# A change to a kernel

A Trainium2 kernel in raw Bass. Each change is traced through the code before it is run; then its result is given, and at the end why.

## The inputs

From the reference program:

~~~python
kernel_name = 'mk_vit_tower_cls_d2_tok_img768_r4_f303fc'
~~~

The reference program's inputs, by name, type and shape:

~~~text
x: float32 [64, 3, 84, 84]
cls_tok: float32 [1, 1, 192]
L0_tok_stem_w: float32 [96, 3, 4, 4]
L0_tok_stem_b: float32 [96]
L0_tok_bn1_g: float32 [96]
L0_tok_bn1_b: float32 [96]
L0_tok_bn1_m: float32 [96]
L0_tok_bn1_v: float32 [96]
L0_tok_off_w: float32 [32, 96, 4, 4]
L0_tok_off_b: float32 [32]
L0_tok_dcn_w: float32 [192, 96, 4, 4]
L0_tok_dcn_b: float32 [192]
L0_tok_bn2_g: float32 [192]
L0_tok_bn2_b: float32 [192]
L0_tok_bn2_m: float32 [192]
L0_tok_bn2_v: float32 [192]
L0_attn_qkv_weight: float32 [576, 192]
L0_attn_proj_weight: float32 [192, 192]
L0_ffn_w1: float32 [768, 192]
L0_ffn_b1: float32 [768]
L0_ffn_alpha_w1: float32 [768]
L0_ffn_alpha_a1: float32 [192]
L0_ffn_w2: float32 [192, 768]
L0_ffn_b2: float32 [192]
L0_ffn_alpha_w2: float32 [192]
L0_ffn_alpha_a2: float32 [768]
L1_attn_qkv_w: float32 [576, 192]
L1_attn_qkv_b: float32 [576]
L1_attn_out_w: float32 [192, 192]
L1_attn_out_b: float32 [192]
L1_attn_rel_pos_emb: float32 [33, 16]
L1_ffn_Ws: float32 [192, 8]
L1_ffn_bs: float32 [8]
L1_ffn_W1: float32 [8, 192, 768]
L1_ffn_b1: float32 [8, 768]
L1_ffn_W2: float32 [8, 768, 192]
L1_ffn_b2: float32 [8, 192]
~~~

## The kernel

This version passes the check below. Parts that the changes do not touch are left out, as marked.

~~~python
import numpy as np
import concourse.bass as bass
from concourse import mybir
from contextlib import ExitStack
F32 = mybir.dt.float32
BF16 = mybir.dt.bfloat16
U32 = mybir.dt.uint32
I32 = mybir.dt.int32
ALU = mybir.AluOpType
ACT = mybir.ActivationFunctionType
AX = mybir.AxisListType
B, CIN, IMG = 64, 3, 84
# ... lines 13 to 16 left out
POS = G2 * G2
TOK = POS + 1
TAPS = KP * KP
C1, D = 96, 192
IPT = 4
NT = B // IPT
TT = IPT * TOK
TP = IPT * POS
# ... lines 25 to 27 left out
H, DH = 12, 16
KC = 96
FF, FM = 768, 6
# ... lines 31 to 36 stand in the diff
def view(ap, dims, off=0, whole=False):
    return bass.AP(ap.tensor, ap.offset + off, ([] if whole else [list(ap.ap[0])]) + [list(d) for d in dims])
def build(nc, io, out, debug_stage=None):
    ctx = ExitStack()
    with ctx:
        def sb(name, shape, dt=F32, scope=ctx):
            return scope.enter_context(nc.sbuf_tensor(name, shape, dt))
        def sem(name):
            return ctx.enter_context(nc.semaphore(name))
# ... lines 46 to 53 stand in the diff
        mask = sb("mask", [TT, IPT])
        sel = sb("sel", [TT, TOK])
        wq1 = sb("wq1", [KC, 2, FF], BF16)
# ... lines 57 to 63 left out
        identb = sb("identb", [128, 128], BF16)
        tri = sb("tri", [TT, 2, TT])
        rev = sb("rev", [TT, E])
# ... lines 67 to 73 stand in the diff
        iota21 = sb("iota21", [TP, G1], scope=tk)
        base = sb("base", [TP, 2 * TAPS], scope=tk)
        off_bias = sb("off_bias", [TP, 2 * TAPS], scope=tk)
        posbase = sb("posbase", [TP, 2 * TAPS], scope=tk)
# ... lines 78 to 94 left out
        raw1 = sb("raw1", [KC, 2, FF], scope=tk)
# ... lines 96 to 106 left out
        samp = sb("samp", [C1, TAPS, IPT, TOK], scope=tk)
        dleak = sb("dleak", [TT, D], scope=tk)
        dmax = sb("dmax", [TT, D], scope=tk)
        tk.close()
# ... lines 111 to 116 stand in the diff
        mv = a2("mv", [TT, 2])
        rstd = a2("rstd", [TT, 1])
        xn = a2("xn", [TT, D])
        xT = a2("xT", [KC + 1, 2, TT])
        hvar = a2("hvar", [TT, 2 * H])
        hroot = a2("hroot", [TT, 2 * H])
        hwork = a2("hwork", [TT, 2 * H])
        wmean = sb("wmean", [KC + 1, 2, 2 * H], scope=blk)
# ... lines 125 to 132 left out
        rden = sb("rden", [D // 3, 3, TT], scope=blk)
        oT0 = a2("oT0", [D // 3, 3, TT])
        se = a2("se", [TT, 2, H // 2 * (TOK + NREL)])
        rel = a2("rel", [TT, H, TOK])
        sc = a2("sc", [TT, H, TOK])
        smax = a2("smax", [TT, H])
        prob = a2("prob", [TT, H, TOK])
        rsum = a2("rsum", [TT, H])
# ... lines 141 to 174 stand in the diff
        start = sb("start", [TT, E])
        slotw = sb("slotw", [TT, NT, E])
        slotf = sb("slotf", [TT, NT])
        slot = sb("slot", [TT, NT], U32)
# ... lines 179 to 190 stand in the diff
        bn_pow = sem("bn_pow")
        fold = sem("fold")
        par_ready = sem("par_ready")
        stem_ready = sem("stem_ready")
        leak_ready = sem("leak_ready")
        hpix_ready = sem("hpix_ready")
        tr_ready = sem("tr_ready")
        tr_evac = sem("tr_evac")
        ones_ready = sem("ones_ready")
        off_ready = sem("off_ready")
        off_evac = sem("off_evac")
        offT_ready = sem("offT_ready")
        pxy_ready = sem("pxy_ready")
        dist_ready = sem("dist_ready")
        abs_ready = sem("abs_ready")
        tent_ready = sem("tent_ready")
        wmap_ready = sem("wmap_ready")
        samp_ready = sem("samp_ready")
        samp_evac = sem("samp_evac")
        dcn_ready = sem("dcn_ready")
        dleak_ready = sem("dleak_ready")
        dmax_ready = sem("dmax_ready")
        h0_ready = sem("h0_ready")
        out_done = sem("out_done")
        names = ("quant_in kcp_ready ke_ready blk_const hr_ready exp1_ready wc wt_in moe_in ms_small attn_par quant_pool quant_dve ln_raw ln_stat ln_eps ln_rstd ln_norm xT_tr xT_evac "
                 "qk_ready v_ready v_evac sq_ready hv_ready "
                 "qx_ready kx_ready qT_tr kT_ready qT_evac s_ready se_ready sr_ready smax_ready sc_ready "
# ... lines 218 to 231 stand in the diff
        off_ps = bank[6][:2 * TAPS, 0:TP]
        qk_ps, xT_ps = bank[1][:TT, 0:2 * D], bank[2][:KC, D:D + 2 * TT]
# ... lines 234 to 237 left out
        small = [(ident, "ident"), (iota21, "iota21"), (base, "base"), (off_bias, "off_b"), (notcls, "notcls"),
                 (wstem, "stem_rows"), (woff, "off_w"), (wdcn, "dcn_w")]
# ... lines 240 to 246 stand in the diff
        late = [(bmask, "bmask")]
# ... lines 248 to 262 stand in the diff
            return isinstance(t, int) and t < n
        def pipelined(eng, body):
            for t in range(-4, 2):
                body(t, t % 2)
            with eng.Fori(2, NT - 5, 2) as t0:
                for u in range(2):
                    body(t0 + u, u)
# ... lines 270 to 272 left out
        def load_x(eng, t, u):
            for r in range(2):
                eng.dma_start(xcol[u][64 * r + 1:64 * r + 49, :, :], io["xcol"][bass.ds(t, 1), r, :, :, :]).then_inc(x_in[u], 16)
        @block.sync
        def _(sp):
            load_x(sp, 0, 0)
            for dst, name in small:
                src = io[name]
                if name == "off_b":
                    src = bass.AP(src.tensor, src.offset, [[0, TP], [1, 2 * TAPS]])
                sp.dma_start(dst[:], src).then_inc(par_in, 16)
            sp.dma_start(bn1[:], bass.AP(io["bn1"].tensor, 0, [[0, 64 + 49], [1, 4 * C1]])).then_inc(par_in, 16)
            sp.dma_start(bn2[:], bass.AP(io["bn2"].tensor, 0, [[0, C1], [1, 5 * D]])).then_inc(par_in, 16)
            load_x(sp, 1, 1)
            sp.wait_ge(pool_const, 1)
            for i in range(IPT):
                sp.dma_start(clsmat[TOK * i:TOK * i + 1, :], io["cls"]).then_inc(par_in, 16)
            for dst, name in quant:
                sp.dma_start(dst[:], bcast(name, dst)).then_inc(S["quant_in"], 16)
            sp.wait_ge(stem_ready, IPT)
            load_x(sp, 2, 0)
            with sp.Fori(1, NT - 3, 2) as t1:
                for u in (1, 0):
                    t = t1 + (1 - u)
                    sp.wait_ge(stem_ready, IPT * t + IPT)
                    load_x(sp, t + 2, u)
            sp.wait_ge(stem_ready, IPT * (NT - 3) + IPT)
# ... lines 300 to 307 stand in the diff
            for u in range(2):
                sp.dma_start(ke[u][:, :, TOK:], io["rel_emb"]).then_inc(S["attn_par"], 16)
            for dst, name in ((w1, "e_w1"), (w2, "e_w2"), (eb2, "e_b2")):
                sp.dma_start(dst[:], io[name]).then_inc(S["moe_in"], 16)
            with sp.Fori(0, NT - 1, 2) as t0:
                for u in range(2):
                    t = t0 + u
                    sp.wait_ge(S["se_ready"], t + 1)
                    sp.dma_start(view(scr[bass.ds(t, 1), :], [[H * NREL, TT], [NREL, H], [1, NREL]], whole=True),
                                 view(se[u][:], [[TOK + NREL, H], [1, NREL]], TOK)).then_inc(qr_out[u], 16)
                    sp.wait_ge(qr_out[u], 8 * t0 + 16)
                    for i in range(IPT):
                        sp.dma_start(rel[u][TOK * i:TOK * i + TOK, :, :],
# ... lines 321 to 342 stand in the diff
            g.memset(clsmat[:], 0.0).then_inc(pool_const, 1)
            g.memset(eps[:], EPS).then_inc(pool_const, 1)
            g.memset(mhalf[:], -0.5).then_inc(pool_const, 1)
# ... lines 346 to 349 left out
            c = S["quant_pool"]
            for n, (raw, al, q) in enumerate(((raw1, view(alw1[:], [[0, 2], [1, FF]]), wq1),
                                              (raw2, view(alw2[:], [[0, FM], [1, D]]), wq2))):
                g.tensor_tensor(raw[:], raw[:], al, ALU.mult).then_inc(c, 1)
                pool.wait_ge(c, 4 * n + 1)
                g.tensor_scalar(raw[:], raw[:], -8.0, 7.0, ALU.max, ALU.min).then_inc(c, 1)
                pool.wait_ge(c, 4 * n + 2)
# ... lines 357 to 365 stand in the diff
                g.tensor_tensor(rst[u][:], mvt[u][:, 1:2], eps[:TT, 0:1], ALU.add).then_inc(S["ln_eps"], 1)
                pool.wait_ge(S["ln_eps"], n)
                g.tensor_tensor(rst[u][:], rst[u][:], mhalf[:TT, 0:1], ALU.pow).then_inc(S["ln_rstd"], 1)
            pool.wait_ge(h0_ready, NT)
# ... lines 370 to 376 stand in the diff
                    for u in range(2):
                        ln_root(2 * l, t0 + u, u, mv, rstd)
                    if l == 0:
                        for u in range(2):
                            n = t0 + u + 1
                            pool.wait_ge(S["hv_ready"], n)
                            g.tensor_tensor(hvar[u][:], hvar[u][:], epsdh[:], ALU.add).then_inc(S["hv_eps"], 1)
                            pool.wait_ge(S["hv_eps"], n)
                            g.tensor_tensor(hvar[u][:], hvar[u][:], mhalf[:TT, 0:2 * H], ALU.pow).then_inc(S["hrstd_ready"], 1)
                            pool.wait_ge(S["hrstd_ready"], n)
                            g.tensor_tensor(qmask[u][:], view(hvar[u][:], [[1, 2 * H], [0, IPT]]),
                                            view(maskdh[:], [[0, 2 * H], [1, IPT]]), ALU.mult).then_inc(S["qmask_ready"], 1)
                    for u in range(2):
# ... lines 390 to 394 left out
                        g.tensor_tensor(kx[u], view(cen[u][:, H, :], [[DH, H], [0, IPT], [1, DH]]),
                                        view(m[:, H, :], [[IPT, H], [1, IPT], [0, DH]]), ALU.mult).then_inc(S["kx_ready"], 1)
# ... lines 397 to 403 left out
            def spread_keys(t, u):
                pool.wait_ge(S["kcp_ready"], t + 1)
                g.tensor_tensor(kx[u], view(kcp[u][:], [[DH, H], [0, IPT], [1, DH]]),
                                view(bmask[:], [[IPT, H], [1, IPT], [0, DH]]), ALU.mult).then_inc(S["kx_ready"], 1)
            def roots1(t, u):
                if has(t + 4):
                    ln_root(2, t + 4, u, mv, rstd)
                if has(t + 3):
# ... lines 412 to 435 stand in the diff
            def stem(t, u, c, first=False):
                if c == 0:
# ... lines 438 to 460 left out
            def turn_offsets(t):
                pe.wait_ge(off_evac, t + 1)
                mm(offT_ps, offsb[:], ident[:2 * TAPS, :2 * TAPS], start=True, stop=True).then_inc(offT_ready, 1)
# ... lines 464 to 478 left out
            def tile(t, u, nxt):
# ... lines 480 to 512 left out
                mm(dcn_ps, notcls[:], shift2[:], start=False, stop=True).then_inc(dcn_ready, 1)
# ... lines 514 to 525 left out
            with pe.Fori(1, NT - 1, 2) as t:
                for u in (1, 0):
                    tile(t + (1 - u), u, True)
            tile(NT - 1, 1, False)
# ... lines 530 to 536 stand in the diff
                    pe.wait_ge(S["v_evac"], NT + t - 1)
                elif not before(t, 2):
                    pe.wait_ge(S["qT_evac"], t - 1)
                for c in range(2):
                    m = tr(xT_ps[:, c * TT:(c + 1) * TT], xn[u][:, c * KC:(c + 1) * KC], ident[:TT, :TT])
                m.then_inc(S["xT_tr"], 1)
# ... lines 543 to 556 left out
            def turn_qk0(t, u):
# ... lines 558 to 560 left out
                for c in range(2 * H // 4):
                    dst = bank[0][:, c * TT:(c + 1) * TT] if c < 4 else bank[2][:, (c - 4) * TT + 0:(c - 3) * TT]
                    m = tr(dst, view(qkp[u][:, 4 * c, :], [[1, 128]]), ident[:TT, :TT])
                m.then_inc(S["qT_tr"], 1)
            def scores0(t, u, c):
                if c == 0:
# ... lines 567 to 569 left out
                    if not before(t, 2):
                        pe.wait_ge(S["hattn_ready"], t - 1)
# ... lines 572 to 660 left out
            def turn_probs(t, u, q):
                if q == 0:
                    pe.wait_ge(S["px_ready"], t + 1)
                    pe.wait_ge(S["hattn_ready"], NT + t)
# ... lines 665 to 702 left out
                if has(t + 2):
                    values(1, t + 2, u)
# ... lines 705 to 711 stand in the diff
                    for c in range(2):
                        m = tr(bank[4 * u][:KC, c * TT:c * TT + TT], mx1[u][:, c * KC:c * KC + KC], ident[:TT, :TT])
                    m.then_inc(S["xT_tr"], 1)
# ... lines 715 to 757 stand in the diff
                for b in range(IPT):
                    act.wait_ge(stem_ready, IPT * t + b + 1)
# ... lines 760 to 791 left out
            def copy(dst, src):
                return nc.scalar.activation(dst, src, ACT.Copy)
            def tokens_out(l, t, u):
                act.wait_ge(S["xT_tr"], l * NT + t + 1)
                copy(xT[u][0:KC, :, :], xT_ps).then_inc(S["xT_evac"], 1)
# ... lines 797 to 834 left out
            def keys_out(t, u):
                act.wait_ge(S["qk_ready"], NT + t + 1)
                copy(kcp[u][:], qk_ps[:, D:2 * D]).then_inc(S["kcp_ready"], 1)
# ... lines 838 to 842 left out
            def queries_out(t, u):
                act.wait_ge(S["qT_tr"], NT + t + 1)
                copy(view(qT[u][:], [[3 * TT, 2], [1, 3 * TT]]), view(bank[4], [[512, 2], [1, 3 * TT]])).then_inc(S["qT_evac"], 1)
            def scores_out(t, u):
                act.wait_ge(S["s_ready"], NT + t + 1)
                copy(se[u][:], psum[:TT, 6:8, 0:H // 2 * (TOK + NREL)]).then_inc(S["se_ready"], 1)
            def probs_out(t, u, q):
                act.wait_ge(S["pT_tr"], 3 * t + q + 1)
                copy(pT[u][:, 4 * q:4 * q + 4, :], bank[(3, 0, 3)[q]][:TT, 0:4 * TT]).then_inc(S["pT_evac"], 1)
            def tile1(t, u):
# ... lines 853 to 863 left out
                if has(t + 1):
                    act.wait_ge(S["sc_ready"], t + 2)
                    nc.scalar.activation(prob[1 - u][:], sc[1 - u][:], ACT.Exp, scale=DH ** -0.5).then_inc(S["exp1_ready"], 1)
                if has(t):
                    act.wait_ge(S["oT_tr"], t + 1)
                    copy(oT[u][0:KC, :, :], bank[0][:KC, 0:2 * TT]).then_inc(S["oT_evac"], 1)
# ... lines 870 to 874 left out
            with act.Fori(0, NT - 1, 2) as t0:
                for u in range(2):
# ... lines 877 to 884 stand in the diff
                    copy(xgT[u][0:KC, :, :], bank[4 * u][:KC, 0:256]).then_inc(S["xgT_evac"], 1)
                for u in range(2):
                    act.wait_ge(S["hid_ready"], j0 + u + 1)
                    nc.scalar.activation(hid[u][:], psum[:, 4 * u + 1:4 * u + 3, 0:384], ACT.Gelu).then_inc(S["hgel_ready"], 1)
                for u in range(2):
                    act.wait_ge(S["hT_tr"], j0 + u + 1)
                    copy(hT[u][:, 0:3, :], bank[4 * u][:, 0:384]).then_inc(S["hTa_evac"], 1)
        @block.vector
        def _(dve):
            v = nc.vector
            def root(x, y, w, eps_, done, n, each=1):
                def step(ins):
                    nonlocal n
                    ins.then_inc(done, 1)
                    n = n + 1
                    dve.wait_ge(done, n)
                step(v.tensor_scalar(x, x, eps_, None, ALU.add))
                step(v.tensor_scalar(y.bitcast(I32), x.bitcast(I32), -0.5, float(0x5f3759df), ALU.mult, ALU.add))
                for _ in range(3):
                    step(v.scalar_tensor_tensor(w, y, -0.5, y, ALU.mult, ALU.mult))
                    step(v.tensor_tensor(w, w, x, ALU.mult))
                    step(v.scalar_tensor_tensor(y, w, 1.5, y, ALU.add, ALU.mult))
                return n
# ... lines 908 to 913 left out
            v.tensor_tensor(inv1[:], inv1[:], bn1[:, 0, :], ALU.mult).then_inc(bn_pow, 1)
            v.tensor_tensor(inv2[:], inv2[:], bn2[:, 0, :], ALU.mult).then_inc(bn_pow, 1)
            dve.wait_ge(bn_pow, n + 2)
            v.tensor_tensor(wstem[:], wstem[:], inv1[:], ALU.mult).then_inc(fold, 1)
            v.tensor_tensor(wdcn[:], wdcn[:], view(inv2[:], [[0, TAPS], [1, D]]), ALU.mult).then_inc(par_ready, 1)
            v.tensor_tensor(shift1[:], bn1[:, 2, :], inv1[:], ALU.mult).then_inc(fold, 1)
            v.tensor_tensor(shift2[:], bn2[0:1, 4, :], bn2[0:1, 2, :], ALU.subtract).then_inc(fold, 1)
            v.tensor_tensor(posbase[:], base[:], off_bias[:], ALU.add).then_inc(par_ready, 1)
            dve.wait_ge(fold, 3)
            v.tensor_tensor(shift1[:], bn1[:, 1, :], shift1[:], ALU.subtract).then_inc(fold, 1)
            v.tensor_tensor(shift2[:], shift2[:], inv2[0:1, :], ALU.mult).then_inc(fold, 1)
# ... lines 925 to 998 left out
            def mean(t0, i, x_sem, stt, mvt):
                for u in range(2):
                    dve.wait_ge(x_sem, t0 + u + 1 + (NT if i == 3 else 0))
                    v.bn_stats(stt[u][:], h[:, bass.ds(t0 + u, 1), :]).then_inc(S["ln_raw"], 1)
                dve.wait_ge(S["ln_raw"], i * NT + t0 + 2)
                v.memset(tick[:], 0.0)
                for u in range(2):
                    v.bn_aggr(mvt[u][:], stt[u][:]).then_inc(S["ln_stat"], 1)
            def norm(t, i, u, mvt, rst, dst):
                dve.wait_ge(S["ln_rstd"], i * NT + t + 1)
                v.tensor_scalar(dst, h[:, bass.ds(t, 1), :], mvt[u][:, 0:1], rst[u][:, 0:1],
                                ALU.subtract, ALU.mult).then_inc(S["ln_norm"], 1)
# ... lines 1011 to 1019 left out
                v.tensor_tensor(h[:, bass.ds(t, 1), :], h[:, bass.ds(t, 1), :], proj_ps[l], ALU.add).then_inc(S["hattn_ready"], 1)
# ... lines 1021 to 1063 left out
            with dve.Fori(0, NT // IPT) as c4:
# ... lines 1065 to 1087 left out
                for i in range(IPT):
                    u, t = i % 2, IPT * c4 + i
                    ht = h[:, bass.ds(t, 1), :]
# ... lines 1091 to 1099 left out
            v.memset(tick[:], 0.0).then_inc(S["blk_const"], 1)
            def spread_queries(t, u):
                dve.wait_ge(S["kcp_ready"], t + 1)
                v.tensor_tensor(qx[u], view(qk_ps, [[DH, H], [0, IPT], [1, DH]]),
                                view(bmask[:], [[IPT, H], [1, IPT], [0, DH]]), ALU.mult).then_inc(S["qx_ready"], 1)
# ... lines 1105 to 1110 left out
            def shifted(t, u):
                dve.wait_ge(S["se_ready"], t + 1)
                dve.wait_ge(rel_in[u], 32 * (t - u) + 64)
                v.tensor_tensor(sc[u][:], view(se[u][:], [[TOK + NREL, H], [1, TOK]]), rel[u][:], ALU.add).then_inc(S["sr_ready"], 1)
                dve.wait_ge(S["sr_ready"], t + 1)
                v.tensor_reduce(smax[u][:], sc[u][:], AX.X, ALU.max).then_inc(S["smax_ready"], 1)
                dve.wait_ge(S["smax_ready"], t + 1)
                v.tensor_tensor(sc[u][:], sc[u][:], view(smax[u][:], [[1, H], [0, TOK]]), ALU.subtract).then_inc(S["sc_ready"], 1)
            def probabilities(t, u):
                dve.wait_ge(S["exp1_ready"], t + 1)
                v.tensor_reduce(rsum[u][:], prob[u][:], AX.X, ALU.add).then_inc(S["rs_ready"], 1)
                dve.wait_ge(S["rs_ready"], t + 1)
                v.reciprocal(rsum[u][:], rsum[u][:]).then_inc(S["rr_ready"], 1)
                dve.wait_ge(S["rr_ready"], NT + t + 1)
                v.tensor_tensor(pmask[u][:], view(rsum[u][:], [[1, H], [0, IPT]]), view(mask[:], [[0, H], [1, IPT]]),
                                ALU.mult).then_inc(S["pmask_ready"], 1)
                dve.wait_ge(S["pmask_ready"], t + 1)
                v.tensor_tensor(view(px[u][:], [[TT, H], [TOK, IPT], [1, TOK]]), view(prob[u][:], [[TOK, H], [0, IPT], [1, TOK]]),
                                view(pmask[u][:], [[IPT, H], [1, IPT], [0, TOK]]), ALU.mult).then_inc(S["px_ready"], 1)
            def tile1(t, u):
# ... lines 1131 to 1138 left out
                if has(t + 1):
                    probabilities(t + 1, 1 - u)
                if has(t):
# ... lines 1142 to 1225 stand in the diff
    from concourse import mybir as mb
    from concourse.bass_utils import run_bass_kernel_spmd
    n = {k: np.asarray(v) for k, v in a.items()}
    f = np.float32
    arr = {}
# ... lines 1231 to 1264 left out
    arr["rel_emb"] = np.broadcast_to(np.tile(emb.T, (2 * IPT, 1))[:, None, :], (128, H // 2, NREL))
    arr["f_b1"] = n["L0_ffn_b1"].reshape(FM, 128).T
    arr["f_b2"] = n["L0_ffn_b2"][None]
    arr["f_w1"] = n["L0_ffn_w1"].T.reshape(2, KC, FF).transpose(1, 0, 2)
    arr["f_w2"] = n["L0_ffn_w2"].T.reshape(FM, 128, D).transpose(1, 0, 2)
    arr["f_aw1"] = n["L0_ffn_alpha_w1"][None]
    arr["f_aw1c"] = n["L0_ffn_alpha_w1"].reshape(FM, 128).T
    arr["f_aw2"] = n["L0_ffn_alpha_w2"][None]
    arr["f_aa1"] = n["L0_ffn_alpha_a1"][None]
    arr["f_aa2"] = n["L0_ffn_alpha_a2"][None]
# ... lines 1275 to 1280 stand in the diff
    arr["e_w1"] = np.concatenate([ew, eb], 0)
    arr["e_w2"] = n["L1_ffn_W2"].reshape(E, FM, 128, D).transpose(2, 0, 1, 3)
    arr["e_b2"] = n["L1_ffn_b2"][None]
    nc = bacc.Bacc("TRN2", target_bir_lowering=False, num_devices=1)
    io, feed = {}, {}
    for k, v in arr.items():
        v = np.ascontiguousarray(v)
        feed[f"in_{k}"] = v
        io[k] = nc.dram_tensor(f"in_{k}", v.shape, mb.dt.from_np(v.dtype), kind="ExternalInput").ap()
# ... lines 1290 to 1293 left out
~~~

## The check

Each version is built for the chip and then run in the instruction-level simulator with its race detector on. The run must end, and the outputs must be finite and agree with the reference within bounds. A version can fail by a data race, a semaphore race, a deadlock, NaN or inf, wrong values, a read of memory that it has not written, or a refusal by the build. The simulator fills memory that was never written with NaN and refuses most reads of bytes that still belong to an earlier tile.

## Change 1, to the kernel above

~~~diff
--- before.py
+++ after.py
@@ -31,6 +31,7 @@
 E = 8
 NREL, MAXREL = 2 * TOK - 1, 16
 NS = (B * TOK + E * 127) // 128
+R_H, R_P, R_ID, ROW = D, 2 * D, 2 * D + 1, 2 * D + 2
 EPS = 1e-5
 SLOPE = 0.01
 MAGIC = 12582912.0
@@ -46,8 +47,8 @@
         psum = ctx.enter_context(nc.psum_tensor("psum", [128, 8, 512], F32))
         bank = [psum[:, i, :] for i in range(8)]
         ident = sb("ident", [128, 128])
-        eps = sb("eps", [128, D])
-        mhalf = sb("mhalf", [128, D])
+        eps = sb("eps", [128, 1])
+        mhalf = sb("mhalf", [128, 1])
         h = sb("h", [TT, NT, D])
         wqkv = [sb(f"wqkv{l}", [KC + 1, 2, 3 * D]) for l in range(2)]
         wproj = [sb("wproj0", [D // 3, 3, D]), sb("wproj1", [KC + 1, 2, D])]
@@ -67,8 +68,12 @@
         upto = sb("upto", [TT, E, E])
         tidx = sb("tidx", [1, NS])
         ones = sb("ones", [1, 128])
-        zeros = sb("zeros", [128, D])
+        tokid = sb("tokid", [TT, NT], U32)
+        mstat = [sb(f"mstat{u}", [TT, 6]) for u in range(2)]
+        mvr = [sb(f"mvr{u}", [TT, 2]) for u in range(2)]
+        mmv = sb("mmv", [TT, NT, 2])
         tick = sb("tick", [1, 1])
+        ptick = sb("ptick", [1, 1])
         wr = sb("wr", [KC + 1, 2, E])
         tk = ExitStack()
         iota21 = sb("iota21", [TP, G1], scope=tk)
@@ -111,6 +116,8 @@
         w1 = sb("w1", [KC + 1, E, 2, FF])
         w2 = sb("w2", [128, E, FM, D])
         eb2 = sb("eb2", [1, E, D])
+        mxT = [sb(f"mxT{u}", [KC + 1, 2, TT]) for u in range(2)]
+        xgT = [sb(f"xgT{u}", [KC + 1, 2, 128]) for u in range(2)]
         blk = ExitStack()
         a2 = lambda name, shape, dt=F32: [sb(f"{name}{u}", shape, dt, scope=blk) for u in range(2)]
         stat = a2("stat", [TT, 6])
@@ -141,34 +148,32 @@
         pmask = a2("pmask", [TT, H, IPT])
         px = a2("px", [TT, H, TT])
         pT0 = px
-        pT = [sb("pT", [TT, H, TT], scope=blk)] * 2
+        turned = sb("turned", [128, H * TT], scope=blk)
+        pT = [view(turned[:TT], [[TT, H], [1, TT]])] * 2
         osb = a2("osb", [TT, D])
         oT = a2("oT", [KC + 1, 2, TT])
         bmask = sb("bmask", [TT, 2 * H, IPT], scope=blk)
         xq = a2("xq", [TT, D], BF16)
         xqT = sb("xqT", [KC, 2, IPT * TT], BF16, scope=blk)
-        gel = a2("gel", [128, IPT * TT])
+        gel = [turned[:, u * IPT * TT:(u + 1) * IPT * TT] for u in range(2)]
         hq = view(qkx[0][:].bitcast(BF16), [[IPT * TT, FM], [1, IPT * TT]])
         f2 = osb
         blk.close()
         moe = ctx
         m2 = lambda name, shape, dt=F32: [sb(f"{name}{u}", shape, dt) for u in range(2)]
-        mstat = m2("mstat", [TT, 6])
-        mmv = m2("mmv", [TT, 2])
-        mrstd = m2("mrstd", [TT, 1])
-        mxn = sb("mxn", [TT, NT, D])
+        mrs = sb("mrs", [TT, NT, 1])
+        mrw = sb("mrw", [TT, NT, 1])
+        mrow = sb("mrow", [TT, NT, ROW])
         mx1 = m2("mx1", [TT, D])
-        mxT = m2("mxT", [KC + 1, 2, TT])
-        lmax = m2("lmax", [TT, 1])
-        lsh = m2("lsh", [TT, E])
-        lex = m2("lex", [TT, E])
-        lsum = m2("lsum", [TT, 1])
-        cand = m2("cand", [TT, E])
-        cmax = m2("cmax", [TT, 1])
-        pmax = sb("pmax", [TT, NT])
+        lmax = sb("lmax", [TT, NT])
+        lsh = sb("lsh", [TT, NT, E])
+        lex = sb("lex", [TT, NT, E])
+        lsum = sb("lsum", [TT, NT])
+        cand = sb("cand", [TT, NT, E])
+        cmax = sb("cmax", [TT, NT])
+        pre = m2("pre", [TT, NT // 2 + NT, E])
         hot = sb("hot", [TT, NT, E])
         rank = sb("rank", [TT, NT, E])
-        cnt = m2("cnt", [TT, E])
         ntile = sb("ntile", [TT, E])
         cum = sb("cum", [TT, E, E])
         ends = sb("ends", [TT, E])
@@ -179,12 +184,10 @@
         past = sb("past", [1, NS, E])
         own = sb("own", [1, NS])
         owner = sb("owner", [1, NS], I32)
-        xg = m2("xg", [128, D])
-        xgT = m2("xgT", [KC + 1, 2, 128])
+        xg = [sb(f"xg{q}", [128, ROW]) for q in range(4)]
         hid = m2("hid", [128, FF])
         hT = m2("hT", [128, FM, 128])
-        yo = sb("yo", [128, NS, D])
-        yg = sb("yg", [TT, NT, D])
+        yo = [sb(f"yo{q}", [128, D]) for q in range(4)]
         par_in = sem("par_in")
         x_in = [sem(f"x_in{u}") for u in range(2)]
         pool_const = sem("pool_const")
@@ -218,14 +221,14 @@
                  "exp_ready rs_ready rr_ready pmask_ready px_ready pT_tr pT_evac o_ready o_evac oT_tr oT_evac "
                  "proj_ready hattn_ready "
                  "fq1 fq2 fq3 xqT_tr xqT_evac fh_ready gel_ready fc_done hq_ready f2_ready f2_scaled f2_sum hffn_ready "
-                 "mxn_ready lg_ready lmax_ready lsh_ready lex_ready lsum_ready cand_ready candm_ready cmax_ready pmax_ready "
-                 "hot_ready rk_ready rank_ready cnt_ready plan slot_ready owner_ready zero_in scat_done "
-                 "hout xgT_tr xgT_evac hid_ready hgel_ready hT_tr hTa_evac hTb_evac y_ready y_evac gath_done").split()
+                 "r_raw r_aggr r_stat root_done mxn_ready lg_ready lmax_ready lsh_ready lex_ready cand_ready cmax_ready pmax_ready "
+                 "hot_ready rk_ready pre_ready plan slot_ready owner_ready rows_in rows_ready scat_done "
+                 "xgT_tr xgT_evac hid_ready hgel_ready hT_tr hTa_evac hTb_evac y_ready y_evac").split()
         S = {k: sem(k) for k in names}
         qr_out = [sem(f"qr_out{u}") for u in range(2)]
         rel_in = [sem(f"rel_in{u}") for u in range(2)]
-        xg_in = [sem(f"xg_in{u}") for u in range(2)]
-        y_out = [sem(f"y_out{u}") for u in range(2)]
+        xg_in = [sem(f"xg_in{q}") for q in range(4)]
+        y_out = [sem(f"y_out{q}") for q in range(4)]
         TG = IPT + TAPS
         stem_ps = [bank[2], bank[3]]
         samp_ps = [bank[4], bank[5]]
@@ -240,7 +243,7 @@
         NPAR = len(small) + 2 + IPT
         weights = [(wqkv[0], "qkv0"), (wqkv[1], "qkv1"), (wproj[0], "proj0"), (wproj[1], "proj1"), (mask, "mask"),
                    (sel, "sel"), (fb1, "f_b1"), (fb2, "f_b2"), (tri, "tri"), (rev, "rev"), (upto, "upto"),
-                   (tidx, "tidx"), (wr, "router")]
+                   (tidx, "tidx"), (wr, "router"), (tokid, "tokid")]
         NW = len(weights)
         quant = [(raw1, "f_w1"), (raw2, "f_w2"), (alw1, "f_aw1"), (alw1c, "f_aw1c"), (alw2, "f_aw2"),
                  (ala1, "f_aa1"), (ala2, "f_aa2")]
@@ -248,15 +251,13 @@
         NL = len(late) + 2
         NQ = IPT * (TOK * H * NREL)
         scr = nc.dram_tensor("rel_scratch", [NT, NQ], F32).ap()
-        xs = nc.dram_tensor("slots_in", [NS * 128, D], F32).ap()
-        ys = nc.dram_tensor("slots_out", [NS * 128, D], F32).ap()
+        xs = nc.dram_tensor("slots_in", [NS * 128, ROW], F32).ap()
         def bcast(name, dst):
             src = io[name]
             if src.shape[0] == 1 and dst.shape[0] > 1:
                 n = int(np.prod(src.shape))
                 return bass.AP(src.tensor, 0, [[0, dst.shape[0]], [1, n]])
             return src
-        FINAL = NT
         def has(t):
             return not isinstance(t, int) or 0 <= t < NT
         def before(t, n):
@@ -300,8 +301,8 @@
             load_x(sp, NT - 1, 1)
             for dst, name in weights:
                 sp.dma_start(dst[:], bcast(name, dst)).then_inc(S["wt_in"], 16)
-            sp.wait_ge(S["ms_small"], 2)
-            sp.dma_start(xs.rearrange("(j p) d -> p j d", p=128), view(zeros[:], [[0, NS], [1, D]])).then_inc(S["zero_in"], 16)
+            sp.dma_start(xs.rearrange("(j p) d -> j p d", p=128),
+                         bass.AP(io["empty"].tensor, 0, [[0, NS], [ROW, 128], [1, ROW]])).then_inc(S["rows_in"], 16)
             sp.wait_ge(h0_ready, NT)
             for dst, name in late:
                 sp.dma_start(dst[:], bcast(name, dst)).then_inc(S["attn_par"], 16)
@@ -321,22 +322,14 @@
                                      view(scr[bass.ds(t, 1), :], [[H * NREL - 1, TOK], [NREL, H], [1, TOK]],
                                           i * TOK * H * NREL + TOK - 1, whole=True)).then_inc(rel_in[u], 16)
             sp.wait_ge(S["scat_done"], 16 * NT)
-            for j in range(2):
-                sp.dma_start(xg[j][:], xs[128 * j:128 * j + 128, :]).then_inc(xg_in[j], 16)
-            with sp.Fori(0, NS - 3, 2) as j0:
-                for u in range(2):
-                    sp.wait_ge(S["xgT_tr"], j0 + u + 1)
-                    sp.dma_start(xg[u][:], xs[bass.ds((j0 + u + 2) * 128, 128), :]).then_inc(xg_in[u], 16)
-                for u in range(2):
-                    sp.wait_ge(S["y_evac"], j0 + u + 3)
-                    sp.dma_start(ys[bass.ds((j0 + u) * 128, 128), :], yo[:, bass.ds(j0 + u, 1), :]).then_inc(y_out[u], 16)
-            for u in range(2):
-                sp.wait_ge(S["y_evac"], NS + u + 1)
-                sp.dma_start(ys[(NS - 2 + u) * 128:(NS - 1 + u) * 128, :], yo[:, NS - 2 + u, :]).then_inc(y_out[u], 16)
-            sp.wait_ge(S["hout"], FINAL)
-            for i in range(IPT):
-                sp.dma_start(out.rearrange("(t i) n d -> i n t d", i=IPT)[i], h[TOK * i:TOK * i + TOK, :, :]).then_inc(out_done, 16)
-            sp.wait_ge(out_done, 16 * IPT)
+            for q in range(4):
+                sp.dma_start(xg[q][:], xs[128 * q:128 * q + 128, :]).then_inc(xg_in[q], 16)
+            with sp.Fori(0, NS - 7, 4) as j0:
+                for q in range(4):
+                    sp.wait_ge(y_out[q], 4 * j0 + 16)
+                    sp.dma_start(xg[q][:], xs[bass.ds((j0 + q + 4) * 128, 128), :]).then_inc(xg_in[q], 16)
+            for q in range(4):
+                sp.wait_ge(y_out[q], 16 * (NS // 4))
         @block.gpsimd
         def _(pool):
             g = nc.gpsimd
@@ -357,9 +350,8 @@
                 g.tensor_scalar(raw[:], raw[:], MAGIC, None, ALU.add).then_inc(c, 1)
                 pool.wait_ge(c, 4 * n + 3)
                 g.tensor_scalar(q[:], raw[:], -MAGIC, None, ALU.add).then_inc(c, 1)
-            g.memset(zeros[:], 0.0).then_inc(S["ms_small"], 1)
             g.memset(ones[:], 1.0).then_inc(S["ms_small"], 1)
-            pool.wait_ge(S["ms_small"], 2)
+            pool.wait_ge(S["ms_small"], 1)
             def ln_root(i, t, u, mvt, rst):
                 n = i * NT + t + 1
                 pool.wait_ge(S["ln_stat"], n)
@@ -370,7 +362,9 @@
             for u in range(2):
                 g.memset(xT[u][KC:KC + 1, :, :], 1.0).then_inc(S["ms_small"], 1)
                 g.memset(oT[u][KC:KC + 1, :, :], 1.0).then_inc(S["ms_small"], 1)
-            pool.wait_ge(S["ms_small"], 6)
+                g.memset(mxT[u][KC:KC + 1, :, :], 1.0).then_inc(S["ms_small"], 1)
+                g.memset(xgT[u][KC:KC + 1, :, :], 1.0).then_inc(S["ms_small"], 1)
+            pool.wait_ge(S["ms_small"], 9)
             pool.wait_ge(S["wt_in"], 16 * NW)
             def attention(l):
                 with pool.Fori(0, NT - 1, 2) as t0:
@@ -412,24 +406,24 @@
                     spread_keys(t + 3, 1 - u)
             pipelined(pool, roots1)
             pool.wait_ge(S["hattn_ready"], 2 * NT)
-            for u in range(2):
-                g.memset(mxT[u][KC:KC + 1, :, :], 1.0).then_inc(S["ms_small"], 1)
-                g.memset(xgT[u][KC:KC + 1, :, :], 1.0).then_inc(S["ms_small"], 1)
-            pool.wait_ge(S["ms_small"], 10)
-            with pool.Fori(0, NT - 1, 2) as t0:
-                for u in range(2):
-                    ln_root(3, t0 + u, u, mmv, mrstd)
+            g.tensor_copy(mrow[:, :, R_H:R_H + D], h[:]).then_inc(S["rows_ready"], 1)
+            g.tensor_copy(mrow[:, :, R_ID].bitcast(U32), tokid[:]).then_inc(S["rows_ready"], 1)
             pool.wait_ge(S["slot_ready"], 1)
+            pool.wait_ge(S["pmax_ready"], 1)
             pool.wait_ge(S["mxn_ready"], NT)
-            pool.wait_ge(S["zero_in"], 16)
+            pool.wait_ge(S["rows_ready"], 2)
+            pool.wait_ge(S["rows_in"], 16)
             for t in range(NT):
                 g.indirect_dma_start(out=xs, out_offset=bass.IndirectOffsetOnAxis(ap=slot[:, t:t + 1], axis=0),
-                                     in_=mxn[:, t, :], in_offset=None).then_inc(S["scat_done"], 16)
-            for u in range(2):
-                pool.wait_ge(y_out[u], 16 * (NS // 2))
-            for t in range(NT):
-                g.indirect_dma_start(out=yg[:, t, :], out_offset=None, in_=ys,
-                                     in_offset=bass.IndirectOffsetOnAxis(ap=slot[:, t:t + 1], axis=0)).then_inc(S["gath_done"], 16)
+                                     in_=mrow[:, t, :], in_offset=None).then_inc(S["scat_done"], 16)
+            with pool.Fori(0, NS - 3, 4) as j0:
+                for q in range(4):
+                    pool.wait_ge(S["y_evac"], j0 + q + 3)
+                    g.tensor_tensor(ptick[:], ones[:, 0:1], ones[:, 0:1], ALU.mult)
+                    g.indirect_dma_start(out=out.rearrange("b n d -> (b n) d"),
+                                         out_offset=bass.IndirectOffsetOnAxis(ap=xg[q][:, R_ID:R_ID + 1].bitcast(U32), axis=0),
+                                         in_=yo[q][:], in_offset=None, bounds_check=B * TOK - 1,
+                                         oob_is_err=False).then_inc(y_out[q], 16)
         @block.tensor
         def _(pe):
             mm = nc.tensor.matmul
@@ -530,7 +524,7 @@
             tr = nc.tensor.transpose
             W = TOK + NREL
             pe.wait_ge(S["wt_in"], 16 * NW)
-            pe.wait_ge(S["ms_small"], 6)
+            pe.wait_ge(S["ms_small"], 9)
             def turn_tokens(l, t, u):
                 pe.wait_ge(S["ln_norm"], 2 * l * NT + t + 1)
                 if l:
@@ -705,7 +699,6 @@
             pe.wait_ge(S["attn_par"], 16 * NL)
             pe.wait_ge(S["blk_const"], 2)
             pipelined(pe, tile1)
-            pe.wait_ge(S["ms_small"], 10)
             with pe.Fori(0, NT - 1, 2) as t0:
                 for u in range(2):
                     pe.wait_ge(S["ln_norm"], 3 * NT + t0 + u + 1)
@@ -715,43 +708,45 @@
                 for u in range(2):
                     pe.wait_ge(S["xT_evac"], 2 * NT + t0 + u + 1)
                     for c in range(2):
-                        m = mm(bank[4 * u + 1][:TT, 0:E], mxT[u][0:KC + c, c, :], wr[0:KC + c, c, :], start=(c == 0), stop=(c == 1))
+                        m = mm(bank[1][:TT, bass.ds(E * (t0 + u), E)], mxT[u][0:KC + c, c, :], wr[0:KC + c, c, :], start=(c == 0), stop=(c == 1))
                     m.then_inc(S["lg_ready"], 1)
-                for u in range(2):
-                    pe.wait_ge(S["hot_ready"], t0 + u + 1)
-                    for c in range(2):
-                        m = mm(bank[4 * u + 2][:TT, c * E:(c + 1) * E], tri[:, c, :], hot[:, bass.ds(t0 + u, 1), :], start=True, stop=True)
-                    m.then_inc(S["rk_ready"], 1)
+            pe.wait_ge(S["hot_ready"], 1)
+            for c in range(2):
+                m = mm(bank[2][:TT, c * NT * E:(c + 1) * NT * E], tri[:, c, :], hot[:], start=True, stop=True)
+            m.then_inc(S["rk_ready"], 1)
             pe.wait_ge(S["moe_in"], 48)
             pe.wait_ge(S["owner_ready"], 1)
-            with pe.Fori(0, NS - 1, 2) as j0:
+            def expert_pair(j, q0):
                 ex = []
                 for u in range(2):
-                    ex.append(nc.tensor.value_load(owner[0:1, bass.ds(j0 + u, 1)], min_val=0, max_val=E - 1))
-                for u in range(2):
-                    pe.wait_ge(xg_in[u], 8 * j0 + 16)
+                    ex.append(nc.tensor.value_load(owner[0:1, bass.ds(j + u, 1)], min_val=0, max_val=E - 1))
+                for u in range(2):
+                    pe.wait_ge(xg_in[q0 + u], 4 * (j - q0) + 16)
                     for c in range(2):
-                        m = tr(bank[4 * u][:KC, c * 128:c * 128 + 128], xg[u][:, c * KC:c * KC + KC], ident[:])
+                        m = tr(bank[4 * u][:KC, c * 128:c * 128 + 128], xg[q0 + u][:, c * KC:c * KC + KC], ident[:])
                     m.then_inc(S["xgT_tr"], 1)
                 for u in range(2):
-                    pe.wait_ge(S["xgT_evac"], j0 + u + 1)
-                    pe.wait_ge(S["y_evac"], j0 + u + 1)
+                    pe.wait_ge(S["xgT_evac"], j + u + 1)
+                    pe.wait_ge(S["y_evac"], j + u + 1)
                     for f in range(2):
                         for c in range(2):
                             wv = w1[0:KC + c, bass.ds(ex[u], 1), c, f * 384:(f + 1) * 384]
                             m = mm(bank[4 * u + 1 + f][:, 0:384], xgT[u][0:KC + c, c, :], wv, start=(c == 0), stop=(c == 1))
                     m.then_inc(S["hid_ready"], 1)
                 for u in range(2):
-                    pe.wait_ge(S["hgel_ready"], j0 + u + 1)
+                    pe.wait_ge(S["hgel_ready"], j + u + 1)
                     for k in range(FM):
                         m = tr(bank[4 * u + 3 * (k // 3)][:, (k % 3) * 128:(k % 3 + 1) * 128], hid[u][:, k * 128:(k + 1) * 128], ident[:])
                     m.then_inc(S["hT_tr"], 1)
                 for u in range(2):
-                    pe.wait_ge(S["hTa_evac"], j0 + u + 1)
-                    pe.wait_ge(S["hTb_evac"], j0 + u + 1)
+                    pe.wait_ge(S["hTa_evac"], j + u + 1)
+                    pe.wait_ge(S["hTb_evac"], j + u + 1)
                     for k in range(FM):
                         mm(bank[4 * u + 1][:, 0:D], hT[u][:, k, :], w2[:, bass.ds(ex[u], 1), k, :], start=(k == 0), stop=False)
                     mm(bank[4 * u + 1][:, 0:D], ones[:], eb2[:, bass.ds(ex[u], 1), :], start=False, stop=True).then_inc(S["y_ready"], 1)
+            with pe.Fori(0, NS - 3, 4) as j0:
+                for q0 in (0, 2):
+                    expert_pair(j0 + q0, q0)
         @block.scalar
         def _(act):
             def front(t, u, first=False):
@@ -877,8 +872,9 @@
                     act.wait_ge(S["xT_tr"], 2 * NT + t0 + u + 1)
                     copy(mxT[u][0:KC, :, :], bank[4 * u][:KC, 0:2 * TT]).then_inc(S["xT_evac"], 1)
                 for u in range(2):
-                    act.wait_ge(S["lsh_ready"], t0 + u + 1)
-                    nc.scalar.activation(lex[u][:], lsh[u][:], ACT.Exp).then_inc(S["lex_ready"], 1)
+                    copy(mrow[:, bass.ds(t0 + u, 1), 0:D], mx1[u][:]).then_inc(S["mxn_ready"], 1)
+            act.wait_ge(S["lsh_ready"], 1)
+            nc.scalar.activation(lex[:], lsh[:], ACT.Exp).then_inc(S["lex_ready"], 1)
             with act.Fori(0, NS - 1, 2) as j0:
                 for u in range(2):
                     act.wait_ge(S["xgT_tr"], j0 + u + 1)
@@ -1142,84 +1138,90 @@
                     residual(1, t)
                 if has(t + 4):
                     norm(t + 4, 2, u, mv, rstd, xn[u][:])
+                if has(t):
+                    dve.wait_ge(S["hattn_ready"], NT + t + 1)
+                    v.memset(tick[:], 0.0)
+                    v.bn_stats(mstat[u][:], h[:, bass.ds(t, 1), :]).then_inc(S["r_raw"], 1)
+                    dve.wait_ge(S["r_raw"], t + 1)
+                    v.memset(tick[:], 0.0)
+                    v.bn_aggr(mvr[u][:], mstat[u][:]).then_inc(S["r_aggr"], 1)
+                    dve.wait_ge(S["r_aggr"], t + 1)
+                    v.tensor_copy(mmv[:, bass.ds(t, 1), :], mvr[u][:]).then_inc(S["r_stat"], 1)
             pipelined(dve, tile1)
-            v.memset(cnt[1][:], 0.0).then_inc(S["cnt_ready"], 1)
-            with dve.Fori(0, NT - 1, 2) as t0:
-                mean(t0, 3, S["hattn_ready"], mstat, mmv)
-                for u in range(2):
-                    norm(t0 + u, 3, u, mmv, mrstd, mx1[u][:])
-                for u in range(2):
-                    t = t0 + u
-                    dve.wait_ge(S["ln_norm"], 3 * NT + t + 1)
-                    v.tensor_copy(mxn[:, bass.ds(t, 1), :], mx1[u][:]).then_inc(S["mxn_ready"], 1)
-                for u in range(2):
-                    t, n, lg = t0 + u, t0 + u + 1, bank[4 * u + 1][:TT, 0:E]
-                    dve.wait_ge(S["lg_ready"], n)
-                    v.tensor_reduce(lmax[u][:], lg, AX.X, ALU.max).then_inc(S["lmax_ready"], 1)
-                    dve.wait_ge(S["lmax_ready"], n)
-                    v.tensor_scalar(lsh[u][:], lg, lmax[u][:, 0:1], None, ALU.subtract).then_inc(S["lsh_ready"], 1)
-                    dve.wait_ge(S["lsh_ready"], n)
-                    v.scalar_tensor_tensor(cand[u][:], lsh[u][:], 0.0, rev[:], ALU.is_ge, ALU.mult).then_inc(S["cand_ready"], 1)
-                    dve.wait_ge(S["cand_ready"], n)
-                    v.tensor_reduce(cmax[u][:], cand[u][:], AX.X, ALU.max).then_inc(S["cmax_ready"], 1)
-                    dve.wait_ge(S["cmax_ready"], n)
-                    v.tensor_scalar(hot[:, bass.ds(t, 1), :], cand[u][:], cmax[u][:, 0:1], None, ALU.is_equal).then_inc(S["hot_ready"], 1)
-                for u in range(2):
-                    t, n = t0 + u, t0 + u + 1
-                    dve.wait_ge(S["lex_ready"], n)
-                    v.tensor_reduce(lsum[u][:], lex[u][:], AX.X, ALU.add).then_inc(S["lsum_ready"], 1)
-                    dve.wait_ge(S["lsum_ready"], n)
-                    v.reciprocal(pmax[:, bass.ds(t, 1)], lsum[u][:]).then_inc(S["pmax_ready"], 1)
-                for u in range(2):
-                    t, n = t0 + u, t0 + u + 1
-                    dve.wait_ge(S["rk_ready"], n)
-                    dve.wait_ge(S["cnt_ready"], n)
-                    v.tensor_tensor(rank[:, bass.ds(t, 1), :], bank[4 * u + 2][:TT, 0:E], cnt[1 - u][:], ALU.add).then_inc(S["rank_ready"], 1)
-                    v.tensor_tensor(cnt[u][:], bank[4 * u + 2][:TT, E:2 * E], cnt[1 - u][:], ALU.add).then_inc(S["cnt_ready"], 1)
+            dve.wait_ge(S["r_stat"], NT)
+            root(mmv[:, :, 1:2], mrs[:], mrw[:], EPS, S["root_done"], 0)
+            def router_norm(t, u):
+                v.tensor_scalar(mx1[u][:], h[:, bass.ds(t, 1), :], mmv[:, bass.ds(t, 1), 0:1], mrs[:, bass.ds(t, 1), :],
+                                ALU.subtract, ALU.mult).then_inc(S["ln_norm"], 1)
+            for u in range(2):
+                router_norm(u, u)
+            for u in range(2):
+                v.memset(pre[u][:, 0:NT // 2, :], 0.0).then_inc(S["pre_ready"], 1)
+            with dve.Fori(0, NT - 3, 2) as t0:
+                for u in range(2):
+                    dve.wait_ge(S["xT_tr"], 2 * NT + t0 + u + 1)
+                    dve.wait_ge(S["mxn_ready"], t0 + u + 1)
+                    router_norm(t0 + u + 2, u)
+            over_e = lambda ap: view(ap, [[1, NT], [0, E]])
+            lg = bank[1][:TT, 0:NT * E]
+            dve.wait_ge(S["lg_ready"], NT)
+            v.tensor_reduce(lmax[:], view(lg, [[E, NT], [1, E]]), AX.X, ALU.max).then_inc(S["lmax_ready"], 1)
+            dve.wait_ge(S["lmax_ready"], 1)
+            v.tensor_tensor(lsh[:], view(lg, [[E, NT], [1, E]]), over_e(lmax[:]), ALU.subtract).then_inc(S["lsh_ready"], 1)
+            dve.wait_ge(S["lsh_ready"], 1)
+            v.scalar_tensor_tensor(cand[:], lsh[:], 0.0, view(rev[:], [[0, NT], [1, E]]), ALU.is_ge, ALU.mult).then_inc(S["cand_ready"], 1)
+            dve.wait_ge(S["cand_ready"], 1)
+            v.tensor_reduce(cmax[:], cand[:], AX.X, ALU.max).then_inc(S["cmax_ready"], 1)
+            dve.wait_ge(S["cmax_ready"], 1)
+            v.tensor_tensor(hot[:], cand[:], over_e(cmax[:]), ALU.is_equal).then_inc(S["hot_ready"], 1)
+            dve.wait_ge(S["lex_ready"], 1)
+            v.tensor_reduce(lsum[:], lex[:], AX.X, ALU.add).then_inc(S["pre_ready"], 1)
+            dve.wait_ge(S["pre_ready"], 3)
+            v.reciprocal(mrow[:, :, R_P], lsum[:]).then_inc(S["pmax_ready"], 1)
+            dve.wait_ge(S["rk_ready"], 1)
+            v.tensor_copy(pre[0][:, NT // 2:, :], bank[2][:TT, NT * E:2 * NT * E]).then_inc(S["pre_ready"], 1)
+            for k in range(4):
+                src, dst, step = pre[k % 2], pre[1 - k % 2], 1 << k
+                dve.wait_ge(S["pre_ready"], 4 + k)
+                v.tensor_tensor(dst[:, NT // 2:, :], src[:, NT // 2:, :], src[:, NT // 2 - step:NT // 2 + NT - step, :],
+                                ALU.add).then_inc(S["pre_ready"], 1)
+            dve.wait_ge(S["pre_ready"], 8)
+            v.tensor_tensor(rank[:], bank[2][:TT, 0:NT * E], pre[0][:, NT // 2 - 1:NT // 2 - 1 + NT, :], ALU.add).then_inc(S["plan"], 1)
             done = S["plan"]
-            dve.wait_ge(S["cnt_ready"], NT + 1)
-            v.tensor_scalar(ntile[:], cnt[1][:], 63.5, 1.0 / 128, ALU.add, ALU.mult).then_inc(done, 1)
-            dve.wait_ge(done, 1)
+            v.tensor_scalar(ntile[:], pre[0][:, NT // 2 + NT - 1, :], 63.5, 1.0 / 128, ALU.add, ALU.mult).then_inc(done, 1)
+            dve.wait_ge(done, 2)
             v.tensor_scalar(ntile[:], ntile[:], MAGIC, None, ALU.add).then_inc(done, 1)
-            dve.wait_ge(done, 2)
+            dve.wait_ge(done, 3)
             v.tensor_scalar(ntile[:], ntile[:], -MAGIC, None, ALU.add).then_inc(done, 1)
-            dve.wait_ge(done, 3)
+            dve.wait_ge(done, 4)
             v.tensor_tensor(cum[:], view(ntile[:], [[0, E], [1, E]]), upto[:], ALU.mult).then_inc(done, 1)
-            dve.wait_ge(done, 4)
+            dve.wait_ge(done, 5)
             v.tensor_reduce(ends[:], cum[:], AX.X, ALU.add).then_inc(done, 1)
-            dve.wait_ge(done, 5)
+            dve.wait_ge(done, 6)
             v.tensor_tensor(start[:], ends[:], ntile[:], ALU.subtract).then_inc(done, 1)
-            dve.wait_ge(done, 6)
-            v.tensor_scalar(start[:], start[:], 128.0, None, ALU.mult).then_inc(done, 1)
-            dve.wait_ge(done, 7)
-            dve.wait_ge(S["rank_ready"], NT)
-            v.tensor_tensor(slotw[:], rank[:], view(start[:], [[0, NT], [1, E]]), ALU.add).then_inc(done, 1)
+            v.tensor_tensor(past[:], view(ends[0:1, :], [[0, NS], [1, E]]), view(tidx[:], [[1, NS], [0, E]]), ALU.is_le).then_inc(done, 1)
             dve.wait_ge(done, 8)
+            v.scalar_tensor_tensor(slotw[:], view(start[:], [[0, NT], [1, E]]), 128.0, rank[:], ALU.mult, ALU.add).then_inc(done, 1)
+            v.tensor_reduce(own[:], past[:], AX.X, ALU.add).then_inc(done, 1)
+            dve.wait_ge(done, 10)
             v.tensor_tensor(slotw[:], slotw[:], hot[:], ALU.mult).then_inc(done, 1)
-            dve.wait_ge(done, 9)
+            v.tensor_scalar(own[:], own[:], float(E - 1), None, ALU.min).then_inc(done, 1)
+            dve.wait_ge(done, 12)
             v.tensor_reduce(slotf[:], slotw[:], AX.X, ALU.add).then_inc(done, 1)
-            dve.wait_ge(done, 10)
+            v.tensor_copy(owner[:], own[:]).then_inc(S["owner_ready"], 1)
+            dve.wait_ge(done, 13)
             v.tensor_copy(slot[:], slotf[:]).then_inc(S["slot_ready"], 1)
-            v.tensor_tensor(past[:], view(ends[0:1, :], [[0, NS], [1, E]]), view(tidx[:], [[1, NS], [0, E]]), ALU.is_le).then_inc(done, 1)
-            dve.wait_ge(done, 11)
-            v.tensor_reduce(own[:], past[:], AX.X, ALU.add).then_inc(done, 1)
-            dve.wait_ge(done, 12)
-            v.tensor_scalar(own[:], own[:], float(E - 1), None, ALU.min).then_inc(done, 1)
-            dve.wait_ge(done, 13)
-            v.tensor_copy(owner[:], own[:]).then_inc(S["owner_ready"], 1)
-            v.memset(lsum[0][:], 0.0).then_inc(S["y_evac"], 2)
-            with dve.Fori(0, NS - 1, 2) as j0:
-                for u in range(2):
-                    dve.wait_ge(S["hT_tr"], j0 + u + 1)
-                    v.tensor_copy(hT[u][:, 3:6, :], bank[4 * u + 3][:, 0:384]).then_inc(S["hTb_evac"], 1)
-                for u in range(2):
-                    dve.wait_ge(S["y_ready"], j0 + u + 1)
-                    v.tensor_copy(yo[:, bass.ds(j0 + u, 1), :], bank[4 * u + 1][:, 0:D]).then_inc(S["y_evac"], 1)
-            dve.wait_ge(S["gath_done"], 16 * NT)
-            dve.wait_ge(S["pmax_ready"], NT)
-            with dve.Fori(0, NT) as t:
-                ht = h[:, bass.ds(t, 1), :]
-                v.scalar_tensor_tensor(ht, yg[:, bass.ds(t, 1), :], pmax[:, bass.ds(t, 1)], ht, ALU.mult, ALU.add).then_inc(S["hout"], 1)
+            v.memset(tick[:], 0.0).then_inc(S["y_evac"], 2)
+            with dve.Fori(0, NS - 3, 4) as j0:
+                for q0 in (0, 2):
+                    for u in range(2):
+                        dve.wait_ge(S["hT_tr"], j0 + q0 + u + 1)
+                        v.tensor_copy(hT[u][:, 3:6, :], bank[4 * u + 3][:, 0:384]).then_inc(S["hTb_evac"], 1)
+                    for u in range(2):
+                        q = q0 + u
+                        dve.wait_ge(S["y_ready"], j0 + q + 1)
+                        v.scalar_tensor_tensor(yo[q][:], bank[4 * u + 1][:, 0:D], xg[q][:, R_P:R_P + 1], xg[q][:, R_H:R_H + D],
+                                               ALU.mult, ALU.add).then_inc(S["y_evac"], 1)
 def kernel(**a):
     import numpy as np
     import concourse.bacc as bacc
@@ -1275,6 +1277,10 @@
     arr["tri"] = np.stack([np.triu(np.ones((TT, TT), f), 1), np.ones((TT, TT), f)], 1)
     arr["rev"] = np.broadcast_to(E - np.arange(E, dtype=f), (TT, E))
     arr["upto"] = np.broadcast_to(np.tril(np.ones((E, E), f)), (TT, E, E))
+    arr["tokid"] = (np.arange(NT)[None] * TT + np.arange(TT)[:, None]).astype(np.uint32)
+    empty = np.zeros((128, ROW), np.uint32)
+    empty[:, R_ID] = B * TOK + np.arange(128)
+    arr["empty"] = empty.view(f)
     arr["tidx"] = np.arange(NS, dtype=f)[None]
     ew = n["L1_ffn_W1"].reshape(E, 2, KC, FF).transpose(2, 0, 1, 3)
     eb = np.stack([np.zeros((E, FF), f), n["L1_ffn_b1"]], 1)[None]
~~~

### Trace

1. The hunks in order.
 - Constants: R_H=D=192, R_P=384, R_ID=385, ROW=386.
 - `eps` and `mhalf` shrink from [128, D] to [128, 1].
 - `zeros` goes. `tokid`, `mstat`, `mvr`, `mmv` and `ptick` arrive outside the block scope.
 - `mxT` and `xgT` move ahead of `blk`. `turned` backs both `pT` and `gel`.
 - Router buffers become whole-batch: `mrow`, `mrs`, `mrw`, `lsh`, `lex`, `cand`, `pre`. `xg` and `yo` become four slots each.
 - Semaphore names and the `xg_in`/`y_out` lists change. `weights` gains `tokid`. `xs` gets ROW columns and `ys` goes.
 - sync: `empty` fills `xs`, four-slot `xg` loads, final waits on `y_out`.
 - gpsimd: `ms_small` totals 9, `mrow` copies, a scatter to `xs`, then a scatter from `yo` to `out`.
 - tensor: logits for all tiles in bank 1, one rank product in bank 2, `expert_pair`.
 - scalar: the copy of `mx1` into `mrow`, one Exp.
 - vector: statistics inside `tile1`, `root`, `router_norm`, a prefix scan in `pre`, the plan, the final `yo` expression.
 - host: `tokid` and `empty`.

2. Sizes. B=64 and IPT=4 give NT=16. G2 stands in a left-out line; `TOK` = 26 and TT = 104 are taken, which fits four TT columns in a 512-word bank. NS = (1664+1016)//128 = 20.

3. `eps` and `mhalf` at width 1: who reads them, and how wide? `ln_root` reads `eps[:TT, 0:1]` and `mhalf[:TT, 0:1]`, with `rst[u]` of shape [TT, 1]. Both fit.

4. The second reader of `mhalf` is in `attention(l)`, under `if l == 0:`, printed in the kernel and in no hunk: `g.tensor_tensor(hvar[u][:], hvar[u][:], mhalf[:TT, 0:2 * H], ALU.pow)`. H is 12, so columns 0 to 23 are asked of a tensor that has one column. `hvar` is `a2("hvar", [TT, 2 * H])`, a [104, 24] operand. The addend beside it is `epsdh[:]`, not `mhalf`, so only the `pow` line is affected.
 - If the slice is bounds-checked, it is refused when the line is traced.
 - If the slice is clamped as in NumPy, it gives [104, 1] against [104, 24], two shapes that an elementwise instruction does not accept.
 - If it were lowered as written, each partition would read 23 words past the end of `mhalf`, out of the allocation that follows, which is `h`; the exponents would not be -0.5.

5. Is that line emitted? It is inside `def attention(l)`, whose call is among the left-out lines. `qmask` is made from `hvar` right below, and `hrstd_ready` is raised by this very instruction. Layer 0's head normalisation has no other printed source, so `attention(0)` must be called. The hunk at 362 and the hunk at 412 leave the line as it is. The same Python body is traced once per `u`, so the first build reaches it.

6. Space. In the block scope, `turned` (12*104*4 = 4992 B) replaces `pT` of the same size and two `gel` of 1664 B. `mxT` and `xgT` add 2*832+2*1024 = 3712 B. `zeros`, `eps` and `mhalf` free about 2.3 KB. The total shrinks slightly. In the last scope `mrow` adds 24704 B, while `mxn` (12288), the old `yo` (15360) and `yg` (12288) go. There is no pressure.

7. `ms_small`: `ones` 1, plus four memsets for each of two `u`, is 9. The gpsimd and tensor waits both ask 9, so they match. The early memsets of `mxT` and `xgT` come after `pool.wait_ge(h0_ready, NT)`, the wait that also guards `xT` over the closed tokenizer scope.

8. Router loop. `router_norm(2,0)` overwrites `mx1[0]` after `xT_tr` 2*NT+1 and `mxn_ready` 1, so both readers are done. The last trip has t0=12 and writes tiles 14 and 15, after which `ln_norm` reaches 4*NT. Logits occupy bank 1 columns 0 to 127, read only after `lg_ready` = 16. Each group opens and closes before the next, so the clearing of a bank's bits that the Trainium skill's PSUM page describes harms no open sum.

9. Scan. `pre_ready`: two memsets, `lsum` makes 3, the copy 4, the steps 5 to 8, with shifts 1, 2, 4, 8 over 16 tiles. The result is back in `pre[0]`, and index NT//2-1 supplies the zero for an exclusive prefix. `plan`: rank 1, ntile 2, 3, 4, cum 5, ends 6, start and past 8, slotw and own 10, the next two 12, slotf 13. The waits agree.

10. Expert ring. For j=0 the tensor queue waits `xg_in[0]` for 16. For j=4 it waits 4*4+16 = 32, supplied by the reload after `y_out[0]` reaches 16. For j=16, q=0 it waits 80, the fifth load. The sync loop stops at j0=12, loading tiles 16 to 19. `yo[q]` is rewritten only after `y_ready`, which follows that reload and so the scatter. gpsimd waits `y_evac` of j0+q+3 with a seed of 2. The final `y_out` is 16*5 = 80. The ring closes.

11. Output rows. Unused slots carry ids of 1664 and above, past `bounds_check=B * TOK - 1`, with `oob_is_err=False`. Their ids differ within one scatter. Banks 1 and 2 are reused for hidden values only after `owner_ready`, later in the vector queue than the reads of `rank`.

12. Weighing. The queues, counts and rings hold where printed. The narrowed `mhalf` does not: the `pow` line still takes 24 columns of a one-column tensor. It would be met while the program is being built, ahead of any simulated instruction, by a slice-range check or by mismatched operand shapes. The smaller alternative is an out-of-bounds read reported in the run. The forecast is a refusal by the build.

Verdict before the run: the build refuses it (chance of passing: 4 in 100).

### Result

The version failed with a data race.

~~~text
RaceCondition: Single-core race (core 0)
WRITE(w1) without proper synchronization with prior op READ(raw1) which is Pool instruction #17, but this WRITE is only synchronized with Pool instructions through #12. The current op is SDMA packets on HWDGE queue of SP (qSPDynamicHW) engines 0 (#71 on engine 0).
Prior Instruction I-295 :  PL TensorScalarPtr wait:S[quant_pool]>=3 out=[dt.bfloat16@wq1_set:[[1536, 96], [1, 1536]]] in=[dt.float32@raw1_set:[[1536, 96], [1, 1536]], -12582912] op0=AluOpType.add reverse0=False op1=AluOpType.bypass reverse1=False apply_transpose=False is_tensor_scalar_addr=False is_scalar_tensor_tensor=False is_tensor_tensor_scan=False negate_second_output=False  update:S[quant_pool]++1
Current Instruction I-146 :  SP DMACopy out=[dt.float32@w1_set:[[12288, 97], [1, 12288]]] in=[dt.float32@in_e_w1_set:[[12288, 97], [1, 12288]]] queue=qSPDynamicHW mode=Copy oob_is_err=True cce_op=AluOpType.bypass single_packet=False ant_dge_precooked=True  update:S[moe_in]+=16
~~~

## Why change 1 failed

Another version passed the same check. Against the failing version:

~~~diff
--- before.py
+++ after.py
@@ -73,7 +73,6 @@
         mvr = [sb(f"mvr{u}", [TT, 2]) for u in range(2)]
         mmv = sb("mmv", [TT, NT, 2])
         tick = sb("tick", [1, 1])
-        ptick = sb("ptick", [1, 1])
         wr = sb("wr", [KC + 1, 2, E])
         tk = ExitStack()
         iota21 = sb("iota21", [TP, G1], scope=tk)
@@ -304,6 +303,7 @@
             sp.dma_start(xs.rearrange("(j p) d -> j p d", p=128),
                          bass.AP(io["empty"].tensor, 0, [[0, NS], [ROW, 128], [1, ROW]])).then_inc(S["rows_in"], 16)
             sp.wait_ge(h0_ready, NT)
+            sp.wait_ge(S["quant_pool"], 8)
             for dst, name in late:
                 sp.dma_start(dst[:], bcast(name, dst)).then_inc(S["attn_par"], 16)
             for u in range(2):
@@ -416,14 +416,13 @@
             for t in range(NT):
                 g.indirect_dma_start(out=xs, out_offset=bass.IndirectOffsetOnAxis(ap=slot[:, t:t + 1], axis=0),
                                      in_=mrow[:, t, :], in_offset=None).then_inc(S["scat_done"], 16)
-            with pool.Fori(0, NS - 3, 4) as j0:
-                for q in range(4):
-                    pool.wait_ge(S["y_evac"], j0 + q + 3)
-                    g.tensor_tensor(ptick[:], ones[:, 0:1], ones[:, 0:1], ALU.mult)
-                    g.indirect_dma_start(out=out.rearrange("b n d -> (b n) d"),
-                                         out_offset=bass.IndirectOffsetOnAxis(ap=xg[q][:, R_ID:R_ID + 1].bitcast(U32), axis=0),
-                                         in_=yo[q][:], in_offset=None, bounds_check=B * TOK - 1,
-                                         oob_is_err=False).then_inc(y_out[q], 16)
+            for j in range(NS):
+                q = j % 4
+                pool.wait_ge(S["y_evac"], j + 3)
+                g.indirect_dma_start(out=out.rearrange("b n d -> (b n) d"),
+                                     out_offset=bass.IndirectOffsetOnAxis(ap=xg[q][:, R_ID:R_ID + 1].bitcast(U32), axis=0),
+                                     in_=yo[q][:], in_offset=None, bounds_check=B * TOK - 1,
+                                     oob_is_err=False).then_inc(y_out[q], 16)
         @block.tensor
         def _(pe):
             mm = nc.tensor.matmul
~~~

`w1` is allocated after `tk.close()`, so it can take the bytes of `raw1`; the message shows that it does. The sync queue loads `w1` from the tuple under `S["moe_in"]`. Pool reads `raw1` last in `g.tensor_scalar(q[:], raw[:], -MAGIC, None, ALU.add)`, printed as I-295 with `S[quant_pool]>=3`: the fourth instruction of n=0.

In the passing kernel the sync queue first met `sp.wait_ge(S["ms_small"], 2)`. Pool issues the memsets of `zeros` and `ones`, the two increments, after both quantisation rounds, so that wait covered them. The change deletes the `zeros` fill and this wait with it. After that place, the only wait left before the load is `sp.wait_ge(h0_ready, NT)`. By the message, the synchronisation reaches only Pool #12, not #17.

The repair adds `sp.wait_ge(S["quant_pool"], 8)`. Two rounds of four increments make 8, so it covers the last reads of `raw1` and of `raw2`. That cures the race. The rule comes from the message. A chip has no other order either: the Trainium skill's overview calls engines independent and unsynchronised access to one memory a real hazard. The long token phase likely hides it (not run).

The trace in hindsight. Step 1 kept only the `empty` fill of the first sync hunk, and no step visited the deleted `sp.wait_ge(S["ms_small"], 2)`. Step 7 counted the gpsimd and tensor waits only. No step asked what the wait covered besides `zeros`. `raw1` with `scope=tk`, `w1` after `tk.close()`, and the memsets standing after the `quant_pool` rounds show its second duty.

Step 5 is false: `attention(0)` need not be called. The body uses `S["hv_eps"]`, `S["hrstd_ready"]` and `S["qmask_ready"]`, and the printed `names` string holds none of them, so a call would fail even in the passing kernel. The `pow` line in step 4 is therefore dead. The passing version still has `mhalf` of [128, 1] and that line, which confirms it. Step 12 built the forecast on this, and its statement that the queues hold where printed is false for the sync queue, whose load of `w1` had lost its order after the reads of `raw1`. The sizes in step 6 and the ring counts in step 10 recount correctly, but step 6 summed space without asking whose bytes the later allocations reuse.

To carry over. When a change deletes a buffer's fill and the wait on it, list every earlier instruction of the producing engine that the wait also covered, and check later DMA writes into reused scope bytes against those. Before blaming an untouched function body, check that its semaphores exist in the printed name list.
